# Long state-space convolution with length mask, dense projection and routed low-rank experts

A Trainium2 kernel in raw Bass, and a series of changes to it. Each change is traced through the code, then its result is given.

Each block of two heads is convolved over 1024 positions in eight chunks of 128: `convolve` multiplies near Toeplitz tiles and carried states, `control` and `scan_states` build the states, and `merge` puts the result into `xt` under a mask. `project` then applies the dense weights plus a gate bank, and `add_lora` adds the low-rank experts. Operands are split into high and low halves so that three matmuls keep the precision. The first and last blocks are unrolled by hand and those between run in `Fori` loops. Every engine has its own in-order queue, and only counting semaphores such as `v_full`, `z_swapped` and `wlo_ready` order accesses to shared buffers across queues.

## The inputs

The reference program's inputs, by name, type and shape:

~~~text
x: float32 [64, 64, 1024]
itok_B_8_3872: int32 [64]
itok_B_0_7: int32 [64]
L0_cond_log_dt: float32 [64]
L0_cond_C: float32 [64, 64, 2]
L0_cond_log_A_real: float32 [64, 64]
L0_cond_A_imag: float32 [64, 64]
L0_cond_D: float32 [64]
L1_cond_W: float32 [1024, 1024]
L1_cond_Wr: float32 [8, 1024]
L1_cond_A: float32 [8, 16, 1024]
L1_cond_B: float32 [8, 1024, 16]
~~~

## The kernel

This version passes the check below. Parts that the changes do not touch are left out, as marked.

~~~python
import math
from contextlib import ExitStack
from functools import partial
import concourse.bass as bass
from concourse import mybir
F32 = mybir.dt.float32
F32R = mybir.dt.float32r
I32 = mybir.dt.int32
U32 = mybir.dt.uint32
ALU = mybir.AluOpType
ACT = mybir.ActivationFunctionType
P = 128
SEQS, HEADS, LEN = 64, 64, 1024
MODES = 64
CH = LEN // P
PAIRS = HEADS // 2
EXPERTS, RANK = 8, 16
ER = EXPERTS * RANK
LANG_BIAS, SCALING = 5.0, 2.0
WCOLS = LEN + ER + EXPERTS
BANKS = [(0, 384), (384, 768), (768, WCOLS)]
BANK_ORDER = (2, 0, 1)
GATE = BANKS[2]
H0 = LEN - GATE[0]
L0 = H0 + ER
SPAN = P
POWERS = SPAN + 1
CARRIED = CH - 1
EVENS, ODDS = slice(0, CARRIED, 2), slice(1, CARRIED - 1, 2)
KPITCH = 2 * P
DUO = 4
DUOS = HEADS // DUO
SQUARE, HALF = 32, LEN // 2
MAGIC = 1.5 * 2.0 ** 23
LN2_HI, LN2_LO = 0.693359375, -2.12194440054690583e-4
TWO_PI = 6.283185
def cond_resid_kernel(nc, x, lengths, languages, log_dt, C, log_A_real, A_imag, D, W, Wr, A, B, out):
    kpad = nc.dram_tensor("kpad", (PAIRS, KPITCH, 2), F32, kind="Internal").ap()
    z_store = nc.dram_tensor("z_store", (2, P, SPAN), F32, kind="Internal").ap()
    kpad_rows = nc.dram_tensor("kpad_rows", (DUO, KPITCH), F32, kind="Internal").ap()
    with ExitStack() as ctx:
        def sb(name, shape, dt=F32):
            return ctx.enter_context(nc.sbuf_tensor(name, shape, dt))
        def pb(name, shape):
            return ctx.enter_context(nc.psum_tensor(name, shape, F32))
        def sem(name):
            return ctx.enter_context(nc.semaphore(name))
# ... lines 48 to 90 left out
        Z = sb("Z", [P, DUO, POWERS])
# ... lines 92 to 102 left out
        DT_RE, TURNS, CC_RE, CC_IM, A_RE, AA_RE, A_IM, AA_IM = range(8)
# ... lines 104 to 158 left out
        W_, A_, WR_, B_ = range(4)
        TILE = [(A_, in_pm, 0), (W_, in_pc, 6), (W_, in_pm, 7), (WR_, in_pm2, 0), (W_, in_pm, 0), (W_, in_pc, 1),
                (W_, in_pm, 2), (W_, in_pc, 3), (W_, in_px, 4), (B_, in_pc, 0), (W_, in_px, 5)]
        WTILES = len(TILE)
# ... lines 163 to 208 left out
        LOOPS = PAIRS // 2 - 2
        START = 16
        FIRST_LOADS = (64, 32 + 16 * 8)
        BLOCK_LOADS = 16 * 8
        FIRST_BLOCKED = 4
        ROUTER = 9
        SCAN = 8
        SWAPS = 3
        DT_STEPS = 16
        A_STEPS = 24
        CC_STEPS = 48
        @block.sync
        def _(sp):
# ... lines 222 to 241 left out
            def block_powers(b, m, first=False):
                n = m - FIRST_BLOCKED
                sp.wait_ge(z2_turned, 2 * b + (n + 2))
                if not first:
                    sp.wait_ge(z_blocks_in, 128 * b + 64 * n)
                sp.dma_start(bass.AP(z_store.tensor, 0, [[SPAN, P], [P * SPAN, 2], [1, SPAN]]),
                             Z2[:, 2 * (m % 2):2 * (m % 2) + 2, :]).then_inc(z_stored, 16)
                if first:
                    sp.wait_ge(b_ready, 8)
# ... lines 251 to 355 left out
            store_result(LOOPS + 1, 0)
            def store_last(j, heads):
                n = BANK_ORDER[j]
                c0, c1 = BANKS[n][0], min(BANKS[n][1], LEN)
# ... lines 360 to 365 left out
            store_last(2, range(1))
        def scan_scalar(k, j, h, staged):
            if staged:
                n = 2 * (j % 2) + h
                return scan_tab[:, k - A_RE, n:n + 1]
            return tab[:, k, 2 * j + h:2 * j + h + 1]
        def gen_scalar(k, g, h, staged):
            if staged:
                return gen_tab[:, k, h:h + 1]
            return tab[:, k, DUO * g + h:DUO * g + h + 1]
        @block.gpsimd
        def _(pool):
# ... lines 378 to 400 left out
            vec.tensor_scalar(bias[:, :], expert_no[:, :], lang_f[:, :], LANG_BIAS, ALU.is_equal, ALU.mult
                              ).then_inc(masks, 1)
            def turn_powers(g, heads):
                pool.wait_ge(z_ready, g + 1)
                for h in heads:
                    ins = vec.tensor_scalar(Z2[:, h, :], Z[:, h, 0:SPAN], gen_scalar(CC_RE, g, h, False), None, ALU.mult)
                ins.then_inc(z_swapped, 1)
            def split_obs(b, m):
                i, s = 2 * b + m, m % 2
                pool.wait_ge(z_ready, b + m // 2 + 1)
                if i > 1:
                    pool.wait_ge(conv_done, i - 1)
                vec.tensor_scalar(zo_hi[s][:, :, :], z_back[s], sigma[:, 0:1], None, ALU.mult).then_inc(zhi_ready, 1)
            def turns_of(g):
                pool.wait_ge(prm_ready, 1)
# ... lines 416 to 419 left out
                ins.then_inc(turn_ready, 1)
            def angles(g):
                pool.wait_ge(turn_ready, g + 1)
                pool.wait_ge(z_ready, g)
                vec.tensor_scalar(angle[:, :, :], turn[:, :, :], MAGIC, None, ALU.add).then_inc(angle_step, 1)
                pool.wait_ge(angle_step, 2 * g)
                vec.tensor_scalar(angle[:, :, :], angle[:, :, :], MAGIC, None, ALU.subtract).then_inc(angle_step, 1)
                pool.wait_ge(angle_step, 2 * g + 1)
                vec.tensor_tensor(angle[:, :, :], angle[:, :, :], turn[:, :, :], ALU.subtract).then_inc(angle_ready, 1)
            def split_rows(b, m):
                i, s = 2 * b + m, m % 2
                pool.wait_ge(xt_ready, i + 1)
                pool.wait_ge(uhi_ready, i + 1)
                pool.wait_ge(ulo_ready, i)
                vec.tensor_tensor(u_lo[s][:, :, :], xt[s][:, :, :], u_hi[s][:, :, :].bitcast(F32), ALU.subtract
                                  ).then_inc(ulo_ready, 1)
            pool.wait_ge(z_ready, 1)
            pool.wait_ge(prm_ready, 2)
            pool.wait_ge(masks, 4)
            for n, (out_half, in_half) in enumerate((halves, halves[::-1])):
                vec.tensor_copy(z_swap[out_half, 2:4, :], Z[in_half, 2:4, 0:SPAN]).then_inc(half_swapped, 1)
                pool.wait_ge(half_swapped, n + 1)
            turn_powers(0, (2, 3))
# ... lines 443 to 449 left out
            turns_of(2)
            pool.wait_ge(ct_full, 2)
            turn_powers(1, range(DUO))
            split_obs(0, 2)
# ... lines 454 to 463 left out
            def stage_second(g):
                vec.tensor_copy(second_tab[:, :], tab[:, CC_IM, bass.ds(g * DUO + 2, 2)]).then_inc(second_staged, 1)
            pool.wait_ge(scan, SCAN * 2)
            stage_scan(1)
            stage_second(2)
            split_rows(0, 3)
            with pool.Fori(1, LOOPS) as b:
                pool.wait_ge(z2_turned, 2 * b)
                stage_gen(b + 2)
                pool.wait_ge(scan, SCAN * (2 * b + 2))
                stage_scan(b + 1)
                pool.wait_ge(z2_turned, 2 * b + 1)
                stage_second(b + 2)
            pool.wait_ge(scan, SCAN * (2 * LOOPS + 2))
            stage_scan(LOOPS + 1)
        @block.scalar
        def _(act):
# ... lines 481 to 484 left out
            def copy_parameters(k, n):
                act.wait_ge(prm_full, n)
                nc.scalar.activation(tab[:, k:k + 2, :], par_psum(k).rearrange("p (k h) -> p k h", k=2), ACT.Copy
                                     ).then_inc(prm_ready, 1)
            def turns_of(g, staged, heads=range(DUO)):
                for h in heads:
                    ins = nc.scalar.activation(turn[:, h, :], pos[:, :], ACT.Identity, bias=phase[:, 0:1],
                                               scale=gen_scalar(TURNS, g, h, staged))
                if heads[-1] == DUO - 1:
                    ins.then_inc(turn_ready, 1)
            def magnitudes(g, staged, reused=False, heads=range(DUO)):
                if reused:
                    act.wait_ge(z_ready, g)
                for h in heads:
                    ins = nc.scalar.activation(mag[:, h, :], pos[:, :], ACT.Exp,
                                               scale=gen_scalar(DT_RE, g, h, staged))
                if heads[-1] == DUO - 1:
                    ins.then_inc(mag_ready, 1)
            def waves(g):
                act.wait_ge(angle_ready, g + 1)
                nc.scalar.activation(angle[:, :, :], angle[:, :, :], ACT.Sin, scale=-TWO_PI).then_inc(sin_ready, 1)
            def swap_powers(g, heads=slice(0, DUO)):
                act.wait_ge(z_ready, g + 1)
                for out_half, in_half in (halves, halves[::-1]):
                    ins = nc.scalar.activation(z_swap[out_half, heads, :], Z[in_half, heads, 0:SPAN], ACT.Copy)
                return ins
            def turn_powers(g, staged):
                if staged:
                    act.wait_ge(z_stored, 32 * g + (START - 16 * FIRST_BLOCKED))
                else:
                    act.wait_ge(ct_full, 2 * g)
                for h in range(DUO):
                    ins = nc.scalar.activation(Z2[:, h, :], Z[:, h, 0:SPAN], ACT.Copy, scale=gen_scalar(CC_RE, g, h, staged))
                ins.then_inc(z_swapped, 1)
            def kernel_row(j):
                act.wait_ge(row_full, j + 1)
                nc.scalar.activation(k_row[j][:, :], row_psum[:, j, :], ACT.Copy).then_inc(k_ready, 1)
            def split_rows(b, m, first=False):
                i, s = 2 * b + m, m % 2
                act.wait_ge(px_full, i + 1)
                if not first:
                    act.wait_ge(ylo_ready, i - 1)
                nc.scalar.activation(xt[s][:, :, :], px[:, :, :], ACT.Copy).then_inc(xt_ready, 1)
                if not first:
                    act.wait_ge(conv_done, i - 1)
                nc.scalar.activation(u_hi[s][:, :, :], px[:, :, :], ACT.Copy).then_inc(uhi_ready, 1)
            def split_turned(b, m):
                i, s = 2 * b + m, m % 2
                act.wait_ge(xt_ready, i + 1)
                act.wait_ge(conv_done, i - 1)
                nc.scalar.activation(u_hi[s][:, :, :], xt[s][:, :, :], ACT.Copy).then_inc(uhi_ready, 1)
            def split_toe(b, m, back=toe_back, first=False):
                i, s = 2 * b + m, m % 2
                act.wait_ge(toe_in[s], 16 * (b + m // 2) + 16)
                if not first:
                    act.wait_ge(near_done, i)
                nc.scalar.activation(t_hi[:, :, :], back[s], ACT.Copy).then_inc(thi_ready, 1)
            def split_obs(b, m, first=False):
                i, s = 2 * b + m, m % 2
                act.wait_ge(z_ready, b + m // 2 + 1)
                if not first:
                    act.wait_ge(conv_done, i - 1)
                nc.scalar.activation(zo_hi[s][:, :, :], z_back[s], ACT.Copy, scale=sigma[:, 0:1]
                                     ).then_inc(zhi_ready, 1)
            def split_ctr(b, m):
                act.wait_ge(ct_full, 2 * b + m + 1)
                nc.scalar.activation(c_hi[:, :, :], ct_psum, ACT.Copy).then_inc(chi_ready, 1)
            def split_ct(b, m):
# ... lines 553 to 558 left out
            def copy_states(b, m, first=False):
                i = 2 * b + m
                act.wait_ge(v_full, i + 1)
                if not first:
                    act.wait_ge(slo_ready, i)
                nc.scalar.activation(state[:, :, EVENS, :], v_psum[:, :, EVENS, :], ACT.Copy).then_inc(evens_ready, 1)
                act.wait_ge(evens_ready, i + 1)
                swap_state(i, slice(0, CARRIED - 1, 2), state).then_inc(v_copied, 1)
            def swap_odd(b, m, n):
                i = 2 * b + m
                act.wait_ge(scan, SCAN * i + 2 * n + 2)
                swap_state(i, slice(2 * n + 1, 2 * n + 2), state).then_inc(swap_ready, 1)
            def split_states(b, m, first=False):
                i = 2 * b + m
                act.wait_ge(scan, SCAN * (i + 1))
                if not first:
                    act.wait_ge(conv_done, i)
                nc.scalar.activation(s_hi[:, :, :, :], state[:, :, :, :], ACT.Copy).then_inc(shi_ready, 1)
            def split_y(b, m):
                s = m % 2
                act.wait_ge(merged, 2 * b + m + 1)
                nc.scalar.activation(y_hi[s][:, :, :], xt[s][:, :, :], ACT.Copy).then_inc(yhi_ready, 1)
            def ratios(b, m):
                act.wait_ge(router, ROUTER * (2 * b + m) + 2)
                nc.scalar.activation(ratio[:, :], top[:, 0:1], ACT.Exp, scale=-1.0, bias=top[:, 1:2]
                                     ).then_inc(ratio_ready, 1)
            def split_gated(b, m):
                act.wait_ge(gt_full, 2 * b + m + 1)
                nc.scalar.activation(gt_hi[:, :], pg[:, 0:P], ACT.Copy).then_inc(gthi_ready, 1)
            def evacuate(b, m, j):
                i, s = 2 * b + m, m % 2
                n = BANK_ORDER[j]
                c0, c1 = BANKS[n][0], min(BANKS[n][1], LEN)
                if j == 0:
                    act.wait_ge(result_dma[s], START + 32 * (b + (m - s) // 2))
                act.wait_ge(proj_done, 3 * i + (j + 1))
                nc.scalar.activation(result[s][:, c0:c1], pm[:, n, 0:c1 - c0], ACT.Copy).then_inc(pm_free, 1)
            def store(b, m, c0=0, c1=LEN, heads=range(2)):
                i, s = 2 * b + m, m % 2
                act.wait_ge(pm_free, 3 * i + 6)
# ... lines 599 to 624 left out
            copy_parameters(CC_RE, 2)
            swap_powers(0, slice(0, 2)).then_inc(z_half, 1)
            split_ctr(0, 0)
            kernel_row(0)
# ... lines 629 to 654 left out
            swap_odd(0, 1, 0)
            weight(7)
            swap_odd(0, 1, 1)
            weight(8)
            swap_odd(0, 1, 2)
            weight(9)
            split_states(0, 1)
            weight(10)
            swap_powers(1).then_inc(duo_swapped, 1)
            ratios(0, 0)
            split_gated(0, 0)
            split_rows(0, 2)
            split_y(0, 1)
            split_ctr(0, 2)
            evacuate(0, 0, 0)
            evacuate(0, 0, 1)
            waves(2)
            evacuate(0, 0, 2)
            split_turned(0, 3)
            copy_states(0, 2)
            split_ctr(0, 3)
            swap_odd(0, 2, 0)
            nc.scalar.activation(warm[:, :], phase[:, 0:1], ACT.Exp)
            swap_odd(0, 2, 1)
            magnitudes(2, False, reused=True, heads=range(1))
            split_toe(0, 2)
            swap_odd(0, 2, 2)
            magnitudes(2, False, heads=range(1, DUO))
            ratios(0, 1)
            split_states(0, 2)
            split_gated(0, 1)
            swap_powers(2)
            turn_powers(2, False)
            copy_states(0, 3)
            swap_odd(0, 3, 0)
            split_y(0, 2)
            evacuate(0, 1, 0)
            evacuate(0, 1, 1)
            for n in range(1, 3):
                swap_odd(0, 3, n)
            def step(b, m, rows_left=True, kernels=True):
                split_toe(b, m + 1)
                evacuate(b, m - 1, 2)
                if rows_left:
                    if m == 1:
                        split_obs(b, m + 2)
                    split_ct(b, m + 2)
                split_states(b, m + 1)
                if rows_left and m == 0:
                    split_obs(b, m + 2)
                if kernels and m == 1:
                    nc.scalar.activation(warm[:, :], phase[:, 0:1], ACT.Exp)
                ratios(b, m)
                if kernels and m == 0:
                    act.wait_ge(gen_staged, b)
                    turns_of(None, True)
                    magnitudes(None, True)
                if kernels and m == 1:
                    swap_powers(b + 2)
                    turn_powers(b + 2, True)
# ... lines 715 to 743 left out
        def _(dve):
# ... lines 745 to 759 left out
            for h in range(2):
                vec.memset(pick[0:MODES, h, h:h + 1], 1.0)
            vec.tensor_scalar(phase[:, 2:4], phase[:, 0:2], TWO_PI, None, ALU.mult).then_inc(tables, 1)
            def angles(g, more=2):
                dve.wait_ge(turn_ready, g + 1)
                vec.tensor_scalar(angle[:, :, :], turn[:, :, :], MAGIC, None, ALU.add).then_inc(angle_step, 1)
                dve.wait_ge(angle_step, g + 1 + more)
                vec.scalar_tensor_tensor(out=angle[:, :, :], in0=angle[:, :, :], scalar=MAGIC, in1=turn[:, :, :],
                                         op0=ALU.subtract, op1=ALU.subtract).then_inc(angle_ready, 1)
            def powers(g, first=False):
                dve.wait_ge(sin_ready, g + 1)
                dve.wait_ge(mag_ready, g + 1)
                if not first:
                    dve.wait_ge(zlo_ready, 2 * g)
                    dve.wait_ge(z_swapped, g)
                vec.tensor_tensor(Z[:, :, :], angle[:, :, :], mag[:, :, :], ALU.mult).then_inc(z_ready, 1)
            def exact_exp(out, x, n, behind):
                k, q, two_k = ex_k[:, 0:n], ex_q[:, 0:n], ex_2k[:, 0:n]
# ... lines 778 to 847 left out
            def far_phases():
# ... lines 849 to 853 left out
                vec.scalar_tensor_tensor(
# ... lines 855 to 857 left out
                    op0=ALU.subtract, op1=ALU.subtract).then_inc(far_step, 1)
            def low_weight(k):
                dve.wait_ge(whi_ready, k + 1)
                turned, hi = tile_views(k, w_hi, bt_hi)
                vec.tensor_tensor(tile_views(k, w_lo, bt_lo)[1], turned, hi.bitcast(F32), ALU.subtract
                                  ).then_inc(wlo_ready, 1)
            def split_rows(b, m):
                i, s = 2 * b + m, m % 2
                dve.wait_ge(xt_ready, i + 1)
                dve.wait_ge(uhi_ready, i + 1)
                vec.tensor_tensor(u_lo[s][:, :, :], xt[s][:, :, :], u_hi[s][:, :, :].bitcast(F32), ALU.subtract
                                  ).then_inc(ulo_ready, 1)
            def turn_rows(b, m):
                i, s = 2 * b + m, m % 2
                dve.wait_ge(rows_in[s], FIRST_LOADS[s] + BLOCK_LOADS * (b + m // 2 - 1))
                dve.wait_ge(ylo_ready, i - 1)
                for d in range(SEQS // SQUARE):
                    turned = xt[s][:, :, :].rearrange("p c (h d b) -> p h c d b", h=2, b=SQUARE)[:, :, :, d, :]
                    blocks = rows[s][:, d * HALF:(d + 1) * HALF].rearrange("p (h c l) -> p h c l", h=2, l=SQUARE)
                    ins = vec.transpose(turned, blocks)
                ins.then_inc(xt_ready, 1)
            def split_toe(b, m, back=toe_back):
                dve.wait_ge(thi_ready, 2 * b + m + 1)
                vec.tensor_tensor(t_lo[:, :, :], back[m % 2], t_hi[:, :, :].bitcast(F32), ALU.subtract
                                  ).then_inc(tlo_ready, 1)
            def split_obs(b, m):
                s = m % 2
                dve.wait_ge(zhi_ready, 2 * b + m + 1)
                vec.scalar_tensor_tensor(out=zo_lo[s][:, :, :], in0=z_back[s], scalar=sigma[:, 0:1],
                                         in1=zo_hi[s][:, :, :].bitcast(F32), op0=ALU.mult, op1=ALU.subtract
                                         ).then_inc(zlo_ready, 1)
            def split_ctr(b, m, kernel=True):
                i, s = 2 * b + m, m % 2
                dve.wait_ge(chi_ready, i + 1)
                if kernel:
                    vec.reduce_sum(k_col[s][:, :], ct_psum[:, :, 0:MODES], axis=mybir.AxisListType.X).then_inc(k_ready, 1)
                vec.tensor_tensor(c_lo[:, :, :], ct_psum, c_hi[:, :, :].bitcast(F32), ALU.subtract
                                  ).then_inc(clo_ready, 1)
# ... lines 896 to 905 left out
            def kernel_column(m):
                vec.reduce_sum(k_col[m % 2][:, :], ct[:, :, 0:MODES], axis=mybir.AxisListType.X).then_inc(k_ready, 1)
            def rotate_pair(g, j, scalars):
                dve.wait_ge(z_swapped, g + 1)
                for h in (2 * j, 2 * j + 1):
                    ins = vec.scalar_tensor_tensor(out=Z2[:, h, :], in0=z_swap[:, h, :], scalar=scalars[h - 2 * j],
                                                   in1=Z2[:, h, :], op0=ALU.mult, op1=ALU.add)
                ins.then_inc(z2_turned, 1)
            def rotate_powers(g, staged):
                dve.wait_ge(z_swapped, g + 1)
                for h in range(DUO):
# ... lines 917 to 920 left out
            def turn_first_powers():
                dve.wait_ge(prm_ready, 2)
                dve.wait_ge(z_ready, 1)
                for h in range(2):
                    ins = vec.tensor_scalar(Z2[:, h, :], Z[:, h, 0:SPAN], gen_scalar(CC_RE, 0, h, False), None, ALU.mult)
                ins.then_inc(z_half, 1)
            def rotate_first_powers(j):
                if j:
                    dve.wait_ge(z_swapped, 1)
                else:
                    dve.wait_ge(z_half, 2)
                for h in (2 * j, 2 * j + 1):
                    ins = vec.scalar_tensor_tensor(out=Z2[:, h, :], in0=z_swap[:, h, :],
                                                   scalar=gen_scalar(CC_IM, 0, h, False), in1=Z2[:, h, :],
                                                   op0=ALU.mult, op1=ALU.add)
                ins.then_inc((z2_half, z2_ready)[j], 1)
            def scan_states(b, m, staged=True):
                i = 2 * b + m
                start = SCAN * i
                def add(chunks, source, at, name, into=None):
                    for h in range(2):
                        ins = vec.scalar_tensor_tensor(
                            out=state[:, h, chunks, :], in0=source[:, h, at, :],
                            scalar=scan_scalar(name, m if staged else i, h, staged),
                            in1=(state if into is None else into)[:, h, chunks, :], op0=ALU.mult, op1=ALU.add)
                    ins.then_inc(scan, 1)
                dve.wait_ge(evens_ready, i + 1)
                add(ODDS, state, slice(0, CARRIED - 1, 2), A_RE, into=v_psum)
                dve.wait_ge(scan, start + 1)
                dve.wait_ge(v_copied, i + 1)
                add(ODDS, swapped, slice(0, CARRIED - 1, 2), A_IM)
                yield
                for n in range(2):
                    one, two = slice(2 * n + 1, 2 * n + 2), slice(2 * n + 3, 2 * n + 4)
                    dve.wait_ge(scan, start + 2 * n + 2)
                    add(two, state, one, AA_RE)
                    dve.wait_ge(scan, start + 2 * n + 3)
                    dve.wait_ge(swap_ready, SWAPS * i + n + 1)
                    add(two, swapped, one, AA_IM)
                    yield
                dve.wait_ge(scan, start + 6)
                add(slice(2, CARRIED, 2), state, ODDS, A_RE)
                dve.wait_ge(scan, start + 7)
                dve.wait_ge(swap_ready, SWAPS * i + 3)
                add(slice(2, CARRIED, 2), swapped, ODDS, A_IM)
                yield
            def split_states(b, m):
                i = 2 * b + m
                dve.wait_ge(shi_ready, i + 1)
                vec.tensor_tensor(s_lo[:, :, :, :], state[:, :, :, :], s_hi[:, :, :, :].bitcast(F32), ALU.subtract
                                  ).then_inc(slo_ready, 1)
            def hold():
                vec.tensor_copy(held[:, :], lang_f[:, :])
            def merge(b, m, behind_conv=hold):
                i, s = 2 * b + m, m % 2
                dve.wait_ge(ulo_ready, i + 1)
                dve.wait_ge(conv_done, i + 1)
                behind_conv()
                for h in range(2):
                    ins = vec.copy_predicated(xt[s][:, :, h * SEQS:(h + 1) * SEQS], valid[:, :, :], pc[:, h, :, :])
                ins.then_inc(merged, 1)
            def split_y(b, m):
                i, s = 2 * b + m, m % 2
                dve.wait_ge(yhi_ready, i + 1)
                vec.tensor_tensor(y_lo[s][:, :, :], xt[s][:, :, :], y_hi[s][:, :, :].bitcast(F32), ALU.subtract
                                  ).then_inc(ylo_ready, 1)
            def route(b, m, behind_logits=hold, behind_top=hold):
                i = 2 * b + m
                gate = pm[:, 2, :]
# ... lines 990 to 1018 left out
            def split_gated(b, m):
                dve.wait_ge(gthi_ready, 2 * b + m + 1)
                vec.tensor_tensor(gt_lo[:, :], pg[:, 0:P], gt_hi[:, :].bitcast(F32), ALU.subtract
                                  ).then_inc(gtlo_ready, 1)
# ... lines 1023 to 1028 left out
            dve.wait_ge(tables, 2)
            vec.scalar_tensor_tensor(out=k_first[:, :], in0=k_first[:, :], scalar=1.0, in1=d_col[:, :],
                                     op0=ALU.add, op1=ALU.add).then_inc(tables, 1)
            low_weight(0)
            dve.wait_ge(far_waved, 2)
            dve.wait_ge(far_magged, 2)
            for half, q, row in ((halves[0], 0, A_RE), (halves[1], 1, A_RE), (halves[1], 0, A_IM)):
                vec.tensor_tensor(tab[half, row:row + 2, :], far_wave[half, q, :, :], far_mag[half, :, :], ALU.mult)
            vec.scalar_tensor_tensor(out=tab[halves[0], A_IM:A_IM + 2, :], in0=far_wave[halves[0], 1, :, :], scalar=-1.0,
                                     in1=far_mag[halves[0], :, :], op0=ALU.mult, op1=ALU.mult).then_inc(chunk_ready, 1)
            dve.wait_ge(chunk_ready, 1)
            scanning = scan_states(0, 0, staged=False)
            next(scanning)
            low_weight(1)
            next(scanning)
            next(scanning)
            split_obs(0, 0)
            next(scanning)
            split_toe(0, 0, toe_rows_back)
            split_states(0, 0)
            rotate_first_powers(1)
            dve.wait_ge(masks, 4)
            dve.wait_ge(xt_ready, 1)
            merge(0, 0)
            low_weight(2)
            split_ctr(0, 1, kernel=False)
            low_weight(3)
            split_y(0, 0)
            low_weight(4)
            low_weight(5)
            scanning = scan_states(0, 1, staged=False)
            next(scanning)
            split_toe(0, 1, toe_rows_back)
            split_obs(0, 1)
            low_weight(6)
            next(scanning)
            low_weight(7)
            next(scanning)
            low_weight(8)
            next(scanning)
            low_weight(9)
            split_states(0, 1)
            low_weight(10)
            powers(1)
            route(0, 0)
            dve.wait_ge(duo_swapped, 1)
            rotate_powers(1, False)
            split_gated(0, 0)
            merge(0, 1)
            split_rows(0, 2)
            split_y(0, 1)
            split_ctr(0, 2)
            split_obs(0, 2)
            turn_rows(0, 3)
            dve.wait_ge(scan_staged, 1)
            scanning = scan_states(0, 2)
            next(scanning)
            split_obs(0, 3)
            split_ctr(0, 3)
            next(scanning)
            next(scanning)
            split_toe(0, 2)
            next(scanning)
            route(0, 1)
            powers(2)
            split_gated(0, 1)
            split_states(0, 2)
            rotate_pair(2, 0, [gen_scalar(CC_IM, 2, h, False) for h in range(2)])
            merge(0, 2)
            scanning = scan_states(0, 3)
            next(scanning)
            split_y(0, 2)
            for _ in scanning:
                pass
            def step(b, m, rows_left=True, kernels=True, ahead=True):
                toe_split = partial(split_toe, b, m + 1)
                if rows_left:
                    obs_split = partial(split_obs, b, m + 2)
                    early, late = (obs_split, toe_split) if m else (toe_split, obs_split)
                    turn_blocks(b, m + 2)
                    early()
                    low_ct(b, m + 2)
                    if kernels and m == 1:
                        powers(b + 2)
                    route(b, m, partial(kernel_column, m + 2), late)
                    turn_rows(b, m + 2)
                else:
                    route(b, m, behind_top=toe_split)
                split_states(b, m + 1)
                if rows_left:
                    split_rows(b, m + 2)
                if kernels and m == 0:
                    angles(b + 2)
# ... lines 1122 to 1144 left out
        def _(pe):
            pe.wait_ge(ident_ready, 1)
            def turn_weight(k):
                what, place, n = TILE[k]
                loaded, staged = {W_: (w_in[n], w_rows[n]), A_: (a_in, a_rows), WR_: (wr_in, wr_rows),
                                  B_: (b_ready, b_sorted)}[what]
                pe.wait_ge(loaded, 8 if what == B_ else 16)
                before = [j for j in range(k) if TILE[j][1] is place]
                if before:
                    pe.wait_ge(wlo_ready, before[-1] + 1)
                if what == WR_:
                    nc.tensor.transpose(place[:, 0:CH * EXPERTS], staged[:, :], ident[0:CH * EXPERTS, 0:CH * EXPERTS]
                                        ).then_inc(wt_full, 1)
                    return
                if what == B_:
                    flat = place.rearrange("p c o -> p (c o)")
                    for f in range(2):
                        for o in range(4):
                            ins = nc.tensor.matmul(
                                flat[:, f * 512 + o:(f + 1) * 512:4],
                                staged[:, f * 4 + o, :, :].rearrange("p e r -> p (e r)"),
                                ident[:, :], is_transpose=True, start=o == 0, stop=True, skip_group_check=True)
                    ins.then_inc(wt_full, 1)
                    return
                for c in range(CH):
                    ins = nc.tensor.matmul(place[:, c, :], staged[:, c * P:(c + 1) * P], ident[:, :], is_transpose=True,
                                           start=c % 4 == 0, stop=True, skip_group_check=True)
                if what == W_:
                    ins = nc.tensor.matmul(place[:, n, :], ident[:, :], ident[:, :], start=False, stop=True,
                                           skip_group_check=True)
                ins.then_inc(wt_full, 1)
# ... lines 1176 to 1178 left out
            def kernel_row(j):
                if j:
                    pe.wait_ge(k_ready, j)
                for h in range(2):
                    ins = nc.tensor.matmul(row_psum[:, j, :], pick[:, h, :], Z2[:, 2 * j + h, :], start=h == 0,
                                           stop=h == 1, skip_group_check=True)
                ins.then_inc(row_full, 1)
            def turn_parameters(k):
# ... lines 1187 to 1189 left out
                ins.then_inc(prm_full, 1)
            def turn_rows(b, m, first=False):
                i, s = 2 * b + m, m % 2
                pe.wait_ge(rows_in[s], 32 * (b + m // 2 + 1))
                if not first:
                    pe.wait_ge(v_copied, i)
                    pe.wait_ge(scan, SCAN * (i - 1) + 1)
                for c in range(CH):
                    ins = nc.tensor.transpose(px[:, c, :], rows[s][:, c * P:(c + 1) * P], ident[:, :])
                ins.then_inc(px_full, 1)
            def three(out, left, right, first, last):
# ... lines 1201 to 1204 left out
                return ins
            def convolve(b, m, first=False):
                i, s = 2 * b + m, m % 2
                pe.wait_ge(uhi_ready, i + 1)
                pe.wait_ge(ulo_ready, i + 1)
                pe.wait_ge(thi_ready, i + 1)
                pe.wait_ge(tlo_ready, i + 1)
                if not first:
                    pe.wait_ge(merged, i)
                for h in range(2):
                    tok = slice(h * SEQS, (h + 1) * SEQS)
                    ins = three(pc[:, h, :, :], (t_hi[:, h, :], t_lo[:, h, :]),
                                (u_hi[s][:, :, tok], u_lo[s][:, :, tok]), True, False)
                ins.then_inc(near_done, 1)
                pe.wait_ge(zhi_ready, i + 1)
                pe.wait_ge(zlo_ready, i + 1)
                pe.wait_ge(shi_ready, i + 1)
                pe.wait_ge(slo_ready, i + 1)
                for h in range(2):
                    ins = three(pc[:, h, 1:CH, :], (zo_hi[s][:, h, :], zo_lo[s][:, h, :]),
                                (s_hi[:, h, :, :], s_lo[:, h, :, :]), False, True)
                ins.then_inc(conv_done, 1)
            def control(b, m, alone=False):
                i, s = 2 * b + m, m % 2
                if alone:
                    pe.wait_ge(evens_ready, i)
                    pe.wait_ge(scan, SCAN * (i - 1) + 1)
                pe.wait_ge(uhi_ready, i + 1)
                pe.wait_ge(ulo_ready, i + 1)
                pe.wait_ge(chi_ready, i + 1)
                pe.wait_ge(clo_ready, i + 1)
                for h in range(2):
                    tok = slice(h * SEQS, (h + 1) * SEQS)
                    ins = three(v_psum[:, h, :, :], (c_hi[:, h, :], c_lo[:, h, :]),
                                (u_hi[s][:, 0:CARRIED, tok], u_lo[s][:, 0:CARRIED, tok]), True, True)
                ins.then_inc(v_full, 1)
            def turn_powers(b, m, first=False):
                if not first:
                    pe.wait_ge(z2_ready, b + m // 2 + 1)
                for h in range(2):
                    ins = nc.tensor.transpose(ct_psum[:, h, :], Z2[:, 2 * (m % 2) + h, :], ident[:, :])
                ins.then_inc(ct_full, 1)
            def add_lora(n):
                c0, c1 = BANKS[n][0], min(BANKS[n][1], LEN)
# ... lines 1249 to 1251 left out
                ins.then_inc(proj_done, 1)
            def project(b, m, j, c0=0, c1=CH):
                i, s = 2 * b + m, m % 2
                n = BANK_ORDER[j]
                o0, o1 = BANKS[n]
                if c0 == 0:
                    pe.wait_ge(pm_free, 3 * i + (j + 1))
                for c in range(c0, c1):
                    for y, w in ((y_hi, w_hi), (y_lo, w_hi), (y_hi, w_lo)):
                        ins = nc.tensor.matmul(pm[:, n, 0:o1 - o0], y[s][:, c, :], w[:, c, o0:o1],
                                               start=(c == 0 and y is y_hi and w is w_hi),
                                               stop=(c == CH - 1 and w is w_lo), skip_group_check=True)
                if j == 0 and c1 == CH:
                    ins.then_inc(gate_done, 1)
            def turn_gates(b, m, tables_split=None):
                pe.wait_ge(gated_ready, 2 * b + m + 1)
                if tables_split is not None:
                    pe.wait_ge(clo_ready, tables_split)
                nc.tensor.transpose(pg[:, 0:P], gated[:, :, :].rearrange("p e r -> p (e r)"), ident[:, :]
                                    ).then_inc(gt_full, 1)
            def add_loras(b, m):
                pe.wait_ge(gthi_ready, 2 * b + m + 1)
                pe.wait_ge(gtlo_ready, 2 * b + m + 1)
                add_lora(BANK_ORDER[0])
                add_lora(BANK_ORDER[1])
            def wait_y(b, m):
                pe.wait_ge(yhi_ready, 2 * b + m + 1)
                pe.wait_ge(ylo_ready, 2 * b + m + 1)
            pe.wait_ge(par_dve, A_STEPS)
            turn_parameters(0)
            turn_rows(0, 0, first=True)
            turn_weight(0)
            turn_weight(1)
            pe.wait_ge(par_dve, CC_STEPS)
            pe.wait_ge(prm_ready, 1)
            turn_parameters(CC_RE)
            keep_busy(pm[:, 2, 0:P], 10)
            pe.wait_ge(z2_half, 1)
            pe.wait_ge(prm_ready, 2)
            turn_powers(0, 0, first=True)
            pe.wait_ge(tables, 2)
            kernel_row(0)
            pe.wait_ge(xt_ready, 1)
            control(0, 0)
            turn_weight(2)
            turn_rows(0, 1)
            keep_busy(pg[:, 0:P], 24)
            pe.wait_ge(wlo_ready, 2)
            convolve(0, 0, first=True)
            turn_powers(0, 1)
            kernel_row(1)
            pe.wait_ge(k_ready, 2)
            turn_weight(3)
            turn_weight(4)
            pe.wait_ge(merged, 1)
            turn_weight(5)
            wait_y(0, 0)
            pe.wait_ge(wlo_ready, 4)
            project(0, 0, 0, 0, 3)
            control(0, 1)
            turn_weight(6)
            project(0, 0, 0, 3, 6)
            turn_weight(7)
            project(0, 0, 0, 6, 8)
            pe.wait_ge(v_copied, 2)
            pe.wait_ge(scan, SCAN + 1)
            turn_weight(8)
            pe.wait_ge(wlo_ready, w_tile(2) + 1)
            project(0, 0, 1, 0, 4)
            turn_weight(9)
            project(0, 0, 1, 4, 8)
            turn_weight(10)
            pe.wait_ge(wlo_ready, 10)
            convolve(0, 1)
            pe.wait_ge(wlo_ready, WTILES)
            turn_rows(0, 2)
            project(0, 0, 2, 0, 3)
            turn_gates(0, 0, 2)
            project(0, 0, 2, 3, 7)
            pe.wait_ge(gthi_ready, 1)
            pe.wait_ge(gtlo_ready, 1)
            turn_powers(0, 2)
            add_loras(0, 0)
            project(0, 0, 2, 7, 8)
            add_lora(BANK_ORDER[2])
            wait_y(0, 1)
            project(0, 1, 0, 0, 4)
            control(0, 2)
            turn_powers(0, 3)
            project(0, 1, 0, 4, 8)
            project(0, 1, 1)
            project(0, 1, 2, 0, 4)
            control(0, 3, alone=True)
            turn_gates(0, 1, 4)
            convolve(0, 2)
            project(0, 1, 2, 4, 6)
            add_loras(0, 1)
            project(0, 1, 2, 6, 8)
            add_lora(BANK_ORDER[2])
            def step(b, m, rows_left=True):
                wait_y(b, m)
                project(b, m, 0)
                project(b, m, 1)
                turn_gates(b, m)
                convolve(b, m + 1)
                if rows_left:
                    control(b, m + 2, alone=True)
                project(b, m, 2, 0, 3)
                add_loras(b, m)
                project(b, m, 2, 3, 8)
                add_lora(BANK_ORDER[2])
            with pe.Fori(1, LOOPS) as b:
                for m in range(2):
                    step(b, m)
            step(LOOPS, 0)
            step(LOOPS, 1)
            step(LOOPS + 1, 0, rows_left=False)
            wait_y(LOOPS + 1, 1)
            project(LOOPS + 1, 1, 0)
            project(LOOPS + 1, 1, 1)
            turn_gates(LOOPS + 1, 1)
            project(LOOPS + 1, 1, 2, 0, 3)
# ... lines 1374 to 1376 left out
_INS = ["x", "itok_B_8_3872", "itok_B_0_7", "L0_cond_log_dt", "L0_cond_C", "L0_cond_log_A_real", "L0_cond_A_imag",
        "L0_cond_D", "L1_cond_W", "L1_cond_Wr", "L1_cond_A", "L1_cond_B"]
def kernel(**inputs):
# ... lines 1380 to 1385 left out
    for name in _INS:
        a = _np.ascontiguousarray(inputs[name])
        arrays[f"in_{name}"] = a
        args.append(nc.dram_tensor(f"in_{name}", a.shape, _mybir.dt.from_np(a.dtype), kind="ExternalInput").ap())
    args.append(nc.dram_tensor("out_0", (SEQS, HEADS, LEN), _mybir.dt.float32, kind="ExternalOutput").ap())
# ... lines 1391 to 1394 left out
~~~

## The check

Each version is built for the chip and then run in the instruction-level simulator with its race detector on. The run must end, and the outputs must be finite and agree with the reference within bounds. A version can fail by a data race (a PSUM bank conflict among them), a semaphore race, a deadlock, NaN or inf, wrong values, a read of memory that it has not written, or a refusal by the build. The simulator fills memory that was never written with NaN and refuses most reads of bytes that still belong to an earlier tile.

## Change 1, to the kernel above

~~~diff
--- before.py
+++ after.py
@@ -1308,7 +1308,6 @@
             wait_y(0, 0)
             pe.wait_ge(wlo_ready, 4)
             project(0, 0, 0, 0, 3)
-            control(0, 1)
             turn_weight(6)
             project(0, 0, 0, 3, 6)
             turn_weight(7)
@@ -1323,30 +1322,29 @@
             turn_weight(10)
             pe.wait_ge(wlo_ready, 10)
             convolve(0, 1)
+            turn_gates(0, 0, 2)
             pe.wait_ge(wlo_ready, WTILES)
             turn_rows(0, 2)
-            project(0, 0, 2, 0, 3)
-            turn_gates(0, 0, 2)
-            project(0, 0, 2, 3, 7)
+            project(0, 0, 2, 0, 4)
             pe.wait_ge(gthi_ready, 1)
             pe.wait_ge(gtlo_ready, 1)
             turn_powers(0, 2)
+            project(0, 0, 2, 4, 7)
             add_loras(0, 0)
             project(0, 0, 2, 7, 8)
             add_lora(BANK_ORDER[2])
-            wait_y(0, 1)
-            project(0, 1, 0, 0, 4)
             control(0, 2)
             turn_powers(0, 3)
-            project(0, 1, 0, 4, 8)
+            wait_y(0, 1)
+            project(0, 1, 0)
+            turn_rows(0, 3)
             project(0, 1, 1)
             project(0, 1, 2, 0, 4)
-            control(0, 3, alone=True)
             turn_gates(0, 1, 4)
             convolve(0, 2)
-            project(0, 1, 2, 4, 6)
             add_loras(0, 1)
-            project(0, 1, 2, 6, 8)
+            control(0, 3)
+            project(0, 1, 2, 4, 8)
             add_lora(BANK_ORDER[2])
             def step(b, m, rows_left=True):
                 wait_y(b, m)
~~~

The change reorders the tensor engine's opening blocks: it drops `control(0, 1)`, moves `turn_gates(0, 0, 2)`, `control(0, 2)` and `control(0, 3)`, splits `project` differently and adds `turn_rows(0, 3)`. Two things are to be checked: whether `v_full` reaches 2 before the tensor engine waits for `v_copied` at 2, and whether `px`, `px_full` and `xt[1]` stay consistent with `turn_rows(0, 3)` on two engines.

`v_copied` is incremented at the end of `copy_states`, behind `act.wait_ge(v_full, i + 1)`. `v_full` is incremented by the last matmul of `control`. After the diff the tensor queue holds `control(0, 0)`, later `turn_weight(7)` and `project(0, 0, 0, 6, 8)`, then `pe.wait_ge(v_copied, 2)`. Its next `control` is `control(0, 2)`, behind that wait, so `v_full` stands at 1. The second count of `v_copied` belongs to i = 1, where the scalar engine parks for `v_full` at 2. The tensor engine parks for `v_copied` at 2, and the matmul that would raise `v_full` lies behind its own wait. The circle is closed.

At the second place, `turn_rows(0, 3)` on the tensor engine waits for `rows_in[1]` at 32 * 2 = 64. The vector `turn_rows(0, 3)` reads the same `rows[1]` but waits for 32 + 128 = 160, so the tensor read could begin with loads still arriving. `xt[1]` still comes from the vector engine's `turn_rows(0, 3)`, which does not use `px`. This second fault sits behind the parked wait and is never reached: the kernel deadlocks.

Verdict: it deadlocks.

Result: the version deadlocked.

~~~text
DeadlockException: Deadlock detected!
simulate(): machine quiescent with 11 timeline(s) still parked — deadlock:
  Core 0: PE waits for ACT, ACT waits for PE.
  The program has branches, so an instruction said to be still to come may never run.
  Core 0: PE is stuck at I-2195 (EventSemaphore, just before kernel.py:1170): v_copied (Sem118) is 1 and must be >= 2. ACT I-630 (Activation, kernel.py:557) would add 1, but comes 3 instructions after I-626, where ACT is stuck; 6 more instructions would add to it.
  Core 0: ACT is stuck at I-626 (EventSemaphore, just before kernel.py:564): v_full (Sem117) is 1 and must be >= 2. PE I-2339 (Matmult, kernel.py:1203) would add 1, but comes 127 instructions after I-2195, where PE is stuck; 5 more instructions would add to it.
[cut]
~~~

## Change 2, to the kernel above

~~~diff
--- before.py
+++ after.py
@@ -508,12 +508,12 @@
                 for out_half, in_half in (halves, halves[::-1]):
                     ins = nc.scalar.activation(z_swap[out_half, heads, :], Z[in_half, heads, 0:SPAN], ACT.Copy)
                 return ins
-            def turn_powers(g, staged):
+            def turn_powers(g, staged, heads=range(DUO)):
                 if staged:
                     act.wait_ge(z_stored, 32 * g + (START - 16 * FIRST_BLOCKED))
                 else:
                     act.wait_ge(ct_full, 2 * g)
-                for h in range(DUO):
+                for h in heads:
                     ins = nc.scalar.activation(Z2[:, h, :], Z[:, h, 0:SPAN], ACT.Copy, scale=gen_scalar(CC_RE, g, h, staged))
                 ins.then_inc(z_swapped, 1)
             def kernel_row(j):
@@ -676,18 +676,18 @@
             swap_odd(0, 2, 0)
             nc.scalar.activation(warm[:, :], phase[:, 0:1], ACT.Exp)
             swap_odd(0, 2, 1)
-            magnitudes(2, False, reused=True, heads=range(1))
             split_toe(0, 2)
             swap_odd(0, 2, 2)
-            magnitudes(2, False, heads=range(1, DUO))
+            magnitudes(2, False, reused=True, heads=range(3))
             ratios(0, 1)
             split_states(0, 2)
+            magnitudes(2, False, heads=range(3, DUO))
             split_gated(0, 1)
-            swap_powers(2)
-            turn_powers(2, False)
+            swap_powers(2).then_inc(duo_swapped, 1)
+            turn_powers(2, False, range(2, DUO))
             copy_states(0, 3)
+            split_y(0, 2)
             swap_odd(0, 3, 0)
-            split_y(0, 2)
             evacuate(0, 1, 0)
             evacuate(0, 1, 1)
             for n in range(1, 3):
~~~

The change regroups `magnitudes(2, ...)`, moves `split_y(0, 2)` earlier, limits the scalar engine's `turn_powers(2, False)` to heads 2 and 3, and makes `swap_powers(2)` increment `duo_swapped`. Two things are to be checked: whether every wait in the new scalar order can be met by the vector queue, and whether `Z2[:, 0:2, :]` holds group 2's `CC_RE` products when `rotate_pair(2, 0, ...)` reads it.

On the vector queue `scan_states(0, 2)` and `route(0, 1)` stand before `powers(2)`. The scalar waits newly ahead of the last magnitude are `ratios(0, 1)`, which serves that `route`, and `split_states(0, 2)`, which asks for `scan` at 24 and `conv_done` at 2. None needs `powers(2)`. `mag_ready` is incremented once, by `heads=range(3, DUO)`. `split_y(0, 2)` asks for `merged` at 3, and `merge(0, 2)` stands before the part of `scan_states(0, 3)` that needs `swap_odd(0, 3, 0)`. The order can be met.

`rotate_pair(2, 0, ...)` waits for `z_swapped` at 3. The gpsimd calls `turn_powers(0, (2, 3))` and `turn_powers(1, range(DUO))` give 2, and the scalar call gives the third. With `range(2, DUO)` that call writes only `Z2[:, 2, :]` and `Z2[:, 3, :]`. The last `CC_RE` products put into `Z2[:, 0:2, :]` belong to group 1. `rotate_pair` takes `in1=Z2[:, h, :]` and adds the `CC_IM` terms of heads 8 and 9 to that leftover. The added `duo_swapped` count writes no product. The semaphores are satisfied, but the kernels of heads 8 and 9 are wrong.

Verdict: it gives wrong values.

Result: the version gave wrong values.

~~~text
output 0 (64, 64, 1024): relative error 2.026e-01 (under 2e-2 is asked for); farthest at (0, 9, 889): 17.021711349487305 for -1.1542303562164307
~~~

## Change 3, to the kernel above

~~~diff
--- before.py
+++ after.py
@@ -508,12 +508,12 @@
                 for out_half, in_half in (halves, halves[::-1]):
                     ins = nc.scalar.activation(z_swap[out_half, heads, :], Z[in_half, heads, 0:SPAN], ACT.Copy)
                 return ins
-            def turn_powers(g, staged):
+            def turn_powers(g, staged, heads=range(DUO)):
                 if staged:
                     act.wait_ge(z_stored, 32 * g + (START - 16 * FIRST_BLOCKED))
                 else:
                     act.wait_ge(ct_full, 2 * g)
-                for h in range(DUO):
+                for h in heads:
                     ins = nc.scalar.activation(Z2[:, h, :], Z[:, h, 0:SPAN], ACT.Copy, scale=gen_scalar(CC_RE, g, h, staged))
                 ins.then_inc(z_swapped, 1)
             def kernel_row(j):
@@ -676,18 +676,18 @@
             swap_odd(0, 2, 0)
             nc.scalar.activation(warm[:, :], phase[:, 0:1], ACT.Exp)
             swap_odd(0, 2, 1)
-            magnitudes(2, False, reused=True, heads=range(1))
             split_toe(0, 2)
             swap_odd(0, 2, 2)
-            magnitudes(2, False, heads=range(1, DUO))
+            magnitudes(2, False, reused=True, heads=range(3))
             ratios(0, 1)
             split_states(0, 2)
+            magnitudes(2, False, heads=range(3, DUO))
             split_gated(0, 1)
-            swap_powers(2)
-            turn_powers(2, False)
+            swap_powers(2).then_inc(duo_swapped, 1)
+            turn_powers(2, False, range(2, DUO))
             copy_states(0, 3)
+            split_y(0, 2)
             swap_odd(0, 3, 0)
-            split_y(0, 2)
             evacuate(0, 1, 0)
             evacuate(0, 1, 1)
             for n in range(1, 3):
@@ -1093,7 +1093,18 @@
             powers(2)
             split_gated(0, 1)
             split_states(0, 2)
-            rotate_pair(2, 0, [gen_scalar(CC_IM, 2, h, False) for h in range(2)])
+            dve.wait_ge(z_ready, 3)
+            dve.wait_ge(ct_full, 4)
+            for h in range(2):
+                ins = vec.tensor_scalar(Z2[:, h, :], Z[:, h, 0:SPAN], gen_scalar(CC_RE, 2, h, False), None, ALU.mult)
+            ins.then_inc(z_half, 1)
+            dve.wait_ge(z_half, 3)
+            dve.wait_ge(duo_swapped, 2)
+            for h in range(2):
+                ins = vec.scalar_tensor_tensor(out=Z2[:, h, :], in0=z_swap[:, h, :],
+                                               scalar=gen_scalar(CC_IM, 2, h, False), in1=Z2[:, h, :],
+                                               op0=ALU.mult, op1=ALU.add)
+            ins.then_inc(z2_turned, 1)
             merge(0, 2)
             scanning = scan_states(0, 3)
             next(scanning)
~~~

The change moves the `CC_RE` products of heads 0 and 1 of `Z2` for group 2 from the scalar to the vector engine and reorders nearby scalar work. Two things are to be checked: whether `z_half` at 3 and `duo_swapped` at 2 are reached only once `Z2` and `z_swap` hold group 2, and whether `ct_full` at 4 covers all earlier readers of `Z2[:, 0:2, :]`.

`z_half` is incremented by `swap_powers(0, slice(0, 2))`, by `turn_first_powers` and now by the second `tensor_scalar`, so 3 means that the new products are in `Z2`. Those read `Z` after `dve.wait_ge(z_ready, 3)`, which `powers(2)` satisfies. `duo_swapped` gets 1 from `swap_powers(1)` and 2 from `swap_powers(2)`, which itself waits for `z_ready` at 3, so `z_swap` then holds group 2. `rotate_powers(1, False)` stands before `powers(2)` on the vector queue, so its reads of the old `z_swap` come first. No scalar wait ahead of `swap_powers(2)` needs the new vector block, so no circle forms.

On the tensor queue `Z2[:, 0:2, :]` is read by `turn_powers(0, 0)`, `kernel_row(0)` and `turn_powers(0, 2)`. The fourth `ct_full` is `turn_powers(0, 3)`, behind all three, and the Trainium skill's TensorE page states that matmuls complete in program order. `block_powers` reads `Z2` after waiting for `z2_turned`, which the new block increments once, as `rotate_pair` did. The scalar call now writes heads 2 and 3 only, so heads 0 and 1 have one writer. Both places hold.

Verdict: it passes the check.

Result: the version passed the check.

## Change 4, on top of change 3

~~~diff
--- before.py
+++ after.py
@@ -683,8 +683,8 @@
             split_states(0, 2)
             magnitudes(2, False, heads=range(3, DUO))
             split_gated(0, 1)
-            swap_powers(2).then_inc(duo_swapped, 1)
-            turn_powers(2, False, range(2, DUO))
+            swap_powers(2)
+            turn_powers(2, False)
             copy_states(0, 3)
             split_y(0, 2)
             swap_odd(0, 3, 0)
~~~

The change makes the scalar engine's `turn_powers(2, False)` write all four heads of `Z2` again and drops the `duo_swapped` increment from `swap_powers(2)`, leaving the vector code as it is. Two things are to be checked: whether `duo_swapped` reaches the 2 that the vector engine waits for, and whether the scalar and vector writes of `Z2[:, 0:2, :]` are ordered against each other.

The printed increments of `duo_swapped` are now `swap_powers(1).then_inc(duo_swapped, 1)` alone, so the count ends at 1. The vector code keeps `dve.wait_ge(duo_swapped, 2)`, where its queue would park for good. That is a fault, but the two `tensor_scalar` products stand ahead of this wait and are issued regardless of it.

The scalar `turn_powers(2, False)` runs `h` over `range(DUO)`, so it writes `Z2[:, 0, :]` and `Z2[:, 1, :]`, which in the version it starts from were the vector engine's alone. It follows `z_ready` at 3, asked by `swap_powers(2)`, and `ct_full` at 4. The vector products are released by the same two counts. The scalar writes are announced by `z_swapped` at 3, for which no vector wait ahead of the products asks. The preceding vector waits on scalar counts, `gthi_ready` at 2 and `shi_ready` at 3, come from calls before `swap_powers(2)`. The vector writes are announced by `z_half`, for which this scalar call does not ask. Two engines write the same bytes unordered, and this data race is met before the queue reaches the unmet wait.

Verdict: it fails with a data race.

Result: the version failed with a data race.

~~~text
RaceCondition: Single-core race (core 0)
WRITE(Z2) without proper synchronization with prior op WRITE(Z2) which is Activation instruction #100, but this WRITE is only synchronized with Activation instructions through #97.
Prior Instruction I-721 : ACT Activation wait:S[ct_full]>=4 out=[dt.float32@Z2_set:[[512, 128], [1, 128]]] in=[dt.float32@Z_set:[[516, 128], [1, 128]], 0, dt.float32@tab_set+136:[[512, 128], [1, 1]], 0] func=ActivationFunctionType.Copy 
[cut]
~~~
